# Re-timing the second FFN's routing and statistics, its row loads and dispatch, and adding warm-up matmuls before each FFN

A Trainium2 kernel in raw Bass, reviewed for correctness before it was run.

## The reference

~~~python
import numpy as np
import jax
import jax.numpy as jnp
def _softmax(x, axis=-1):
    return jax.nn.softmax(x, axis=axis)
def _gelu(x):
    return jax.nn.gelu(x, approximate=True)
def _silu(x):
    return jax.nn.silu(x)
def _sigmoid(x):
    return jax.nn.sigmoid(x)
def _layernorm(x, axis=-1, eps=1e-05):
    m = jnp.mean(x, axis=axis, keepdims=True)
    v = jnp.var(x, axis=axis, keepdims=True)
    return (x - m) / jnp.sqrt(v + eps)
def _scatter_add(tgt, idx, src, axis=0):
    return tgt.at[idx].add(src)
def _segment_sum(src, seg, n):
    return jax.ops.segment_sum(src, seg, n)
kernel_name = 'mk_macaron_d1_jaxref_r8_d5aca3'
def setup_inputs(seed: int=0):
    np.random.seed(seed)
    _w = jnp.asarray
    def _L0_attn_setup():
        import jax, jax.numpy as jnp
        import numpy as np
        EMBED = 128
        HEADS = 16
        HDIM = EMBED // HEADS
        B, S = (4, 512)
        key = jax.random.key(seed)
        ks = jax.random.split(key, 11)
        scale = 1.0 / np.sqrt(EMBED)
        def lin(k):
            return jax.random.uniform(k, (EMBED, EMBED), jnp.float32, -scale, scale)
        def bias(k):
            return jax.random.uniform(k, (EMBED,), jnp.float32, -scale, scale)
        return {'x': jax.random.normal(ks[0], (B, S, EMBED), jnp.float32), 'Wq': lin(ks[1]), 'bq': bias(ks[2]), 'Wk': lin(ks[3]), 'bk': bias(ks[4]), 'Wv': lin(ks[5]), 'bv': bias(ks[6]), 'Wg': lin(ks[7]), 'bg': bias(ks[8]), 'Wo': lin(ks[9]), 'bo': bias(ks[10])}
    _L0_attn_in = _L0_attn_setup()
    def _L0_ffn_setup():
        import jax, jax.numpy as jnp
        import numpy as np
        B, T, D, F, E = (4, 256, 128, 512, 8)
        key = jax.random.key(seed)
        k = jax.random.split(key, 7)
        x = jax.random.normal(k[0], (B, T, D), dtype=jnp.float32)
        wr = jax.random.normal(k[1], (D,), dtype=jnp.float32)
        br = jnp.zeros((), dtype=jnp.float32)
        W1 = jax.random.normal(k[2], (E, D, F), dtype=jnp.float32) * 0.02
        b1 = jnp.zeros((E, F), dtype=jnp.float32)
        W2 = jax.random.normal(k[3], (E, F, D), dtype=jnp.float32) * 0.02
        b2 = jnp.zeros((E, D), dtype=jnp.float32)
        return {'x': x, 'wr': wr, 'br': br, 'W1': W1, 'b1': b1, 'W2': W2, 'b2': b2}
    _L0_ffn_in = _L0_ffn_setup()
    _d = {'L0_attn_x': _L0_attn_in['x'], 'L0_attn_Wq': _L0_attn_in['Wq'], 'L0_attn_bq': _L0_attn_in['bq'], 'L0_attn_Wk': _L0_attn_in['Wk'], 'L0_attn_bk': _L0_attn_in['bk'], 'L0_attn_Wv': _L0_attn_in['Wv'], 'L0_attn_bv': _L0_attn_in['bv'], 'L0_attn_Wg': _L0_attn_in['Wg'], 'L0_attn_bg': _L0_attn_in['bg'], 'L0_attn_Wo': _L0_attn_in['Wo'], 'L0_attn_bo': _L0_attn_in['bo'], 'L0_ffn_wr': _L0_ffn_in['wr'], 'L0_ffn_br': _L0_ffn_in['br'], 'L0_ffn_W1': _L0_ffn_in['W1'], 'L0_ffn_b1': _L0_ffn_in['b1'], 'L0_ffn_W2': _L0_ffn_in['W2'], 'L0_ffn_b2': _L0_ffn_in['b2']}
    _x0 = _d['L0_attn_x']
    _d['L0_attn_x'] = jax.random.normal(jax.random.fold_in(jax.random.key(seed), 1), (8, 256, 128), dtype=_x0.dtype)
    del _x0
    return _d
def reference(L0_attn_x, L0_attn_Wq, L0_attn_bq, L0_attn_Wk, L0_attn_bk, L0_attn_Wv, L0_attn_bv, L0_attn_Wg, L0_attn_bg, L0_attn_Wo, L0_attn_bo, L0_ffn_wr, L0_ffn_br, L0_ffn_W1, L0_ffn_b1, L0_ffn_W2, L0_ffn_b2):
    def _L0_attn_ref(x, Wq, bq, Wk, bk, Wv, bv, Wg, bg, Wo, bo):
        import jax, jax.numpy as jnp
        import numpy as np
        EMBED = 128
        HEADS = 16
        HDIM = EMBED // HEADS
        B, S = (4, 512)
        b, s, _ = x.shape
        def split_heads(t):
            return t.reshape(b, s, HEADS, HDIM).transpose(0, 2, 1, 3)
        q = split_heads(x @ Wq + bq)
        k = split_heads(x @ Wk + bk)
        v = split_heads(x @ Wv + bv)
        q = jax.nn.elu(q) + 1.0
        k = jax.nn.elu(k) + 1.0
        kv = jnp.einsum('bhsd,bhse->bhde', k, v)
        attn = jnp.einsum('bhsd,bhde->bhse', q, kv)
        attn = attn.transpose(0, 2, 1, 3).reshape(b, s, EMBED)
        gate = jax.nn.sigmoid(x @ Wg + bg)
        out = gate * attn @ Wo + bo
        return out
    def _L0_ffn_ref(x, wr, br, W1, b1, W2, b2):
        import jax, jax.numpy as jnp
        import numpy as np
        B, T, D, F, E = (4, 256, 128, 512, 8)
        keys = jnp.einsum('btd,d->bt', x, wr) + br
        expert_idx = jnp.mod(jnp.floor(keys).astype(jnp.int32), W1.shape[0])
        out = jnp.zeros_like(x)
        for e in range(W1.shape[0]):
            h = jax.nn.relu(jnp.einsum('btd,df->btf', x, W1[e]) + b1[e])
            y = jnp.einsum('btf,fd->btd', h, W2[e]) + b2[e]
            out = jnp.where((expert_idx == e)[..., None], y, out)
        return out
    x = L0_attn_x
    x = x + 0.5 * _L0_ffn_ref(_layernorm(x, axis=-1), L0_ffn_wr, L0_ffn_br, L0_ffn_W1, L0_ffn_b1, L0_ffn_W2, L0_ffn_b2)
    x = x + _L0_attn_ref(_layernorm(x, axis=-1), L0_attn_Wq, L0_attn_bq, L0_attn_Wk, L0_attn_bk, L0_attn_Wv, L0_attn_bv, L0_attn_Wg, L0_attn_bg, L0_attn_Wo, L0_attn_bo)
    x = x + 0.5 * _L0_ffn_ref(_layernorm(x, axis=-1), L0_ffn_wr, L0_ffn_br, L0_ffn_W1, L0_ffn_b1, L0_ffn_W2, L0_ffn_b2)
    return x
_drawn_inputs = setup_inputs
def setup_inputs(seed=0):
    import zlib
    import numpy as np
    out = dict(_drawn_inputs(seed))
    spreads = {'L0_ffn_b1': (0.0, 0.1), 'L0_ffn_b2': (0.0, 0.1)}
    factors = {'L0_attn_bq': 4.332, 'L0_attn_bk': 3.913, 'L0_attn_bo': 47.369, 'L0_ffn_W1': 2.799}
    for name, (base, spread) in spreads.items():
        noise = np.random.default_rng([zlib.crc32(name.encode()), seed]).standard_normal(out[name].shape)
        drawn = base * np.exp(spread * noise) if base else spread * noise
        out[name] = jnp.asarray(drawn.astype(out[name].dtype))
    for name, factor in factors.items():
        out[name] = (out[name] * factor).astype(out[name].dtype)
    return out
~~~

## The kernel before

This version passed the check below.

Parts that the change does not touch are left out, as marked.

~~~python
from contextlib import ExitStack
import numpy as np
import concourse.bass as bass
from concourse import mybir
FP32, FP16, BF16 = mybir.dt.float32, mybir.dt.float16, mybir.dt.bfloat16
I32, U32 = mybir.dt.int32, mybir.dt.uint32
ALU = mybir.AluOpType
ACT = mybir.ActivationFunctionType
AX = mybir.AxisListType
P = 128
B, S, D = 8, 256, 128
E, F = 8, 512
TOKENS = B * S
TT = TOKENS // P
FC = F // P
NX = TT - 1
NT = E + NX
HT = TT // 2
PARTS = ((0, 0, TT), (1, 0, HT), (1, HT, TT))
PER_BATCH = S // P
HEAD = 8
EPS = 1e-5
GROUPS = 4
GT = TT // GROUPS
ID, ROW, WIDE = D, D + 4, D + 4 + D
WIDTH = (ROW, WIDE)
NSCALE = 4096.0
WTOP = 2.0 ** 14
HSCALE = 2.0 ** -19
HUNIT = HSCALE * NSCALE
HALF = F // 2
W1H, W1L, W2H, W2L = (k * F for k in range(4))
B1, B2, BLOCK = 4 * HALF, 4 * HALF + FC, 4 * HALF + FC + D
STAGED = 2 * E * F // BLOCK
SPARED = 7 * TT * D // 2 // BLOCK
RING = STAGED + SPARED
XIN = 15
FIRST_ROWS = 10
YB = 10
AHEAD = 2
def build(nc, x_d, wq_d, bq_d, wk_d, bk_d, wv_d, bv_d, wg_d, bg_d, wo_d, bo_d,
          wr_d, br_d, w1_d, b1_d, w2_d, b2_d, out_d, sorted_d, y_d):
    ctx = ExitStack()
    with ctx:
        def sb(name, shape, dt=FP32):
            return ctx.enter_context(nc.sbuf_tensor(name, shape, dt))
        def ps(name, shape, dt=FP32):
            return ctx.enter_context(nc.psum_tensor(name, shape, dt))
        def sem(name):
            return ctx.enter_context(nc.semaphore(name))
        def fp16_view(t, n):
            return t[:].rearrange("p n w -> p (n w)").bitcast(FP16).rearrange("p (n w) -> p n w", n=n)
        norm = sb("norm", [P, TT, D])
        yin = sb("yin", [P, TT, D])
# ... lines 55 to 86 left out
        rfl, rex = sb("rfl", [P, TT], I32), sb("rex", [P, TT], I32)
        onehot = sb("onehot", [P, E * TT], BF16)
        tot, scan, pre, rank = sb("tot", [P, E * TT]), sb("scan", [P, E * TT]), sb("pre", [P, E * TT]), sb("rank", [P, E * TT])
        beyond, newer0, newer, slot0, slot1, slot2, slot3 = (
            sb(n, [P, E * TT]) for n in ("beyond", "newer0", "newer", "slot0", "slot1", "slot2", "slot3"))
        cnt, cnti, extra, extra_end = sb("cnt", [P, E]), sb("cnti", [P, E], I32), sb("extra", [P, E], I32), sb("extra_end", [P, E])
        adj0, adj, newer_from = sb("adj0", [P, E]), sb("adj", [P, E]), sb("newer_from", [P, E])
        cnt2, cnt3, rank_base0, rank_base, extra_end2 = (sb(n, [P, E]) for n in ("cnt2", "cnt3", "rank_base0", "rank_base", "extra_end2"))
        extra2 = sb("extra2", [P, E], I32)
        end0, added_end, adj20, adj2a, adj2 = (sb(n, [P, E]) for n in ("end0", "added_end", "adj20", "adj2a", "adj2"))
        posf, pos = sb("posf", [P, TT]), sb("pos", [P, TT], I32)
        past, tef, te0, tef2 = sb("past", [P, NX, E]), sb("tef", [P, NX]), sb("te0", [P, NX]), sb("tef2", [P, NX])
        te = sb("te", [P, 2, NX], I32)
        wsum, wmax, wmaxt, wdiag = sb("wsum", [P, 2, E // 2]), sb("wmax", [P, 4]), sb("wmaxt", [4, 1]), sb("wdiag", [4, 4])
        gmax, sexp, sinv, sup = sb("gmax", [P, 4]), sb("sexp", [P, 4]), sb("sinv", [P, 4]), sb("sup", [P, 4])
        cy, ca, cg, s1h = sb("cy", [P, 1]), sb("ca", [P, 1]), sb("cg", [P, 1]), sb("s1h", [P, 1])
        xin = sb("xin", [P, XIN, WIDE])
        xin16 = fp16_view(xin, XIN)
        xt = sb("xt", [P, 3, 2, P], FP16)
        h32 = sb("h32", [P, 3, FC, P])
        hh, hl = sb("hh", [P, 3, FC, P], FP16), sb("hl", [P, 3, FC, P], FP16)
        ybuf = sb("ybuf", [P, YB, D])
        nh2, nl2 = sb("nh2", [P, 2, PER_BATCH, D], FP16), sb("nl2", [P, 2, PER_BATCH, D], FP16)
        nt_sb = sb("nt_sb", [P, 2, 2, S], FP16)
        pair = lambda k: spare[:, 2 * S * k:2 * S * (k + 1)].rearrange("p (b n) -> p b n", b=2)
        qe, qr, qm, qt, gt, gat = (pair(k) for k in range(6))
        ke, kk = (pair(k).rearrange("p b (t n) -> p b t n", t=PER_BATCH) for k in (6, 7))
# ... lines 114 to 140 left out
        L = [{n: sem(f"f{f}_{n}") for n in ("xt_done", "xt_copied", "h_done", "relu_done", "y_added",
# ... lines 142 to 150 left out
        kv1_ready, ke_ready, k_ready = sem("kv1_ready"), sem("ke_ready"), sem("k_ready")
        kvh_done, kvm_ready, at_done, gated_ready = sem("kvh_done"), sem("kvm_ready"), sem("at_done"), sem("gated_ready")
        o_done, x2_ready = sem("o_done"), sem("x2_ready")
        block = ctx.enter_context(nc.Block())
        x_v = x_d.rearrange("b (h p) d -> p (b h) d", p=P)
        out_v = out_d.rearrange("b (h p) d -> p (b h) d", p=P)
        group = lambda i: slice(GT * i, GT * i + GT)
        NORM1 = [(0, 2), (2, 2), (4, 4), (8, 4), (12, 4)]
        ROOTS = [(0, 0, TT)] + [(1, t, m) for t, m in NORM1] \
            + [(2, 0, HT), (2, HT, HT // 2), (2, HT + HT // 2, HT // 2)]
        FIRST1, FIRST2 = 1, 1 + len(NORM1)
        norm1_of = lambda t: next(g for g, (t0, m) in enumerate(NORM1) if t0 <= t < t0 + m)
        TURNS = B + 2
        HALF_TURN = B // 2 + 2
        def tile_weights(t):
            if t < E:
                return blocks16[:, t], blocks[:, t]
            w = ring[(t - E) % RING]
            return w.bitcast(FP16), w
        def moved(f, k, total, places):
            return 16 * (f * len(range(k % places, total, places)) + k // places + 1)
        @block.sync
        def _(sp):
# ... lines 174 to 200 left out
            def ffn_loads(f):
# ... lines 202 to 208 left out
                def rows_in(t):
                    if t >= XIN:
                        sp.wait_ge(s["xt_done"], t - XIN + 1)
                        sp.wait_ge(stored[(t - XIN) % YB], moved(f, t - XIN, NT, YB))
                    sp.dma_start(xin[:, t % XIN, 0:WIDTH[f]], sorted_d[f][t * P:(t + 1) * P, :]).then_inc(xin_ready[t % XIN], 16)
                sp.wait_ge(routed, (1, 4)[f])
                early = 2 if f else 0
                for x in range(early):
                    weights(x)
                for p, (g, t0, t1) in enumerate(PARTS):
                    if g == f:
                        sp.wait_ge(dispatched[p], 16 * (t1 - t0))
                for t in range(FIRST_ROWS):
                    rows_in(t)
                if f == 0:
                    sp.wait_ge(w_low, E)
                t = FIRST_ROWS
                for x in range(early, NX):
                    weights(x)
                    if t < NT:
                        rows_in(t)
                        t += 1
                for t in range(t, NT):
                    rows_in(t)
                for t in range(NT - YB, NT):
                    sp.wait_ge(stored[t % YB], moved(f, t, NT, YB))
            ffn_loads(0)
            for i, (t, m) in enumerate(NORM1):
                sp.dma_start(yin[:, t:t + m, :], y_d.rearrange("(t p) d -> p t d", p=P)[:, t:t + m, :]
                             ).then_inc(y_in[i], 16)
            fill(1)
            ffn_loads(1)
        @block.gpsimd
        def _(pool):
            n = [0]
            G = nc.gpsimd
# ... lines 245 to 274 left out
            def root(k):
                ln, t, m = ROOTS[k]
                pool.wait_ge(var_ready, k + 1)
                G.tensor_tensor(rs0[ln][:, t:t + m], var[ln][:, t:t + m], minus_half[:, t:t + m], ALU.pow
                                ).then_inc(pow_ready, 1)
            def row_lows(b):
                pool.wait_ge(row_high, B + b + 1)
                v = slice(PER_BATCH * b, PER_BATCH * (b + 1))
                G.tensor_tensor(rows16[:, v, D:2 * D], norm[:, v, :], rows16[:, v, 0:D],
                                ALU.subtract).then_inc(row_low[1], 1)
            def dispatch(p):
                f, t0, t1 = PARTS[p]
                pool.wait_ge(filled[f], 16)
                pool.wait_ge(routed, p + 1)
                for j in range(t0, t1):
                    pool.wait_ge(row_low[p], (j - t0) // PER_BATCH + 1)
                    G.indirect_dma_start(
                        sorted_d[f], bass.IndirectOffsetOnAxis(ap=pos[:, j:j + 1].bitcast(U32), axis=0),
                        rows[:, j, 0:WIDTH[f]], None).then_inc(dispatched[p], 16)
            def collect(f, t):
                s, u = L[f], t % YB
                pool.wait_ge(s[("y_evac", "y_added")[f]], t + 1)
                G.indirect_dma_start(
                    (y_d, out_d.rearrange("b s d -> (b s) d"))[f],
                    bass.IndirectOffsetOnAxis(ap=xin[:, t % XIN, ID:ID + 1].bitcast(U32), axis=0),
                    ybuf[:, u, :], None, bounds_check=TOKENS - 1, oob_is_err=False).then_inc(stored[u], 16)
            def attention_lows(b):
# ... lines 302 to 304 left out
                G.tensor_tensor(nl2[:, b % 2], norm[:, PER_BATCH * b:PER_BATCH * (b + 1), :], nh2[:, b % 2],
                                ALU.subtract).then_inc(n2_low, 1)
            root(0)
            dispatch(0)
# ... lines 309 to 315 left out
            for i in range(TURNS):
                if i == HALF_TURN:
                    root(FIRST2)
                if i < B:
                    k = i % 2
                    pool.wait_ge(qe_ready, i + 1)
                    G.tensor_scalar(qm[:, k], qe[:, k], 1.0, None, ALU.min).then_inc(qm_ready, 1)
                    pool.wait_ge(qm_ready, i + 1)
                    if i >= 2:
# ... lines 325 to 330 left out
                if i < B:
                    v = slice(PER_BATCH * i, PER_BATCH * (i + 1))
                    pool.wait_ge(x1_ready, norm1_of(PER_BATCH * i) + 1)
                    G.tensor_tensor(x1bo[:, v, :], xres[:, v, :],
                                    bob[:].rearrange("p (a n) -> p a n", a=1).to_broadcast([P, PER_BATCH, D]),
                                    ALU.add).then_inc(x1bo_ready, 1)
                if i == HALF_TURN + 2:
                    for b in range(B // 2):
                        row_lows(b)
            root(FIRST2 + 1)
            root(FIRST2 + 2)
            dispatch(1)
            dispatch(2)
            for t in range(NT):
                collect(1, t)
        @block.scalar
        def _(act):
            A = nc.scalar
            def normalise(ln, b, done):
                for j in range(PER_BATCH * b, PER_BATCH * (b + 1)):
                    ins = A.activation(norm[:, j, :], xres[:, j, :], ACT.Identity, bias=shift[ln][:, j:j + 1],
                                       scale=rstd[ln][:, j:j + 1])
                ins.then_inc(normed, 1)
                act.wait_ge(normed, done)
            def row_highs(f, b):
                normalise(2 * f, b, (2 * B if f else 0) + b + 1)
                v = slice(PER_BATCH * b, PER_BATCH * (b + 1))
                A.activation(rows16[:, v, 0:D], norm[:, v, :], ACT.Copy).then_inc(row_high, 1)
            def weight_sum(i, k):
# ... lines 360 to 408 left out
            def attention_highs(b):
                act.wait_ge(rstd_ready, FIRST1 + 1 + norm1_of(PER_BATCH * b))
                normalise(1, b, B + b + 1)
                if b >= 2:
# ... lines 413 to 425 left out
            for i in range(TURNS):
# ... lines 427 to 447 left out
                if i == HALF_TURN + 1:
                    act.wait_ge(rstd_ready, FIRST2 + 1)
                    row_highs(1, 0)
                if i == HALF_TURN + 2:
                    for b in range(1, B // 2):
                        row_highs(1, b)
            for b in range(B // 2, B):
                act.wait_ge(rstd_ready, FIRST2 + 2)
                row_highs(1, b)
            ffn(1)
        @block.tensor
        def _(pe):
            MM, T = nc.tensor.matmul, nc.tensor.transpose
            def split_matmul(out, whi, wlo, xhi, xlo):
                MM(out, whi, xhi, start=True, stop=False)
                MM(out, whi, xlo, start=False, stop=False)
                return MM(out, wlo, xhi, start=False, stop=True)
            def rank_tokens(p):
                pe.wait_ge(onehot_ready, p + 1)
                n = E * (PARTS[p][2] - PARTS[p][1])
                MM(r_ps[:, 1, 0:n], ones16[:], onehot[:, 0:n], start=True, stop=True)
                MM(r_ps[:, 0, 0:n], before[:], onehot[:, 0:n], start=True, stop=True).then_inc(ranked, 1)
            def ffn(f):
                s = L[f]
                def turn(t):
                    pe.wait_ge(xin_ready[t % XIN], moved(f, t, NT, XIN))
                    if t >= 2:
                        pe.wait_ge(s["xt_copied"], t - 1)
                    for a in range(2):
                        ins = T(xt_ps[t % 2][:, a, :], xin16[:, t % XIN, a * D:(a + 1) * D], ident16[:])
                    ins.then_inc(s["xt_done"], 1)
                def first(t):
                    w, _ = tile_weights(t)
                    pe.wait_ge(s["xt_copied"], t + 1)
                    if t >= 3:
                        pe.wait_ge(s["relu_done"], t - 2)
                    if t < E:
                        if f == 0:
                            pe.wait_ge(w_low, t + 1)
                    else:
                        x = t - E
                        pe.wait_ge(block_ready[x % RING], moved(f, x, NX, RING))
                    for c in range(FC):
                        hi, lo = (w[:, o + c * P:o + (c + 1) * P] for o in (W1H, W1L))
                        ins = split_matmul(h_ps[t % 3][:, c, :], hi, lo, xt[:, t % 3, 0, :], xt[:, t % 3, 1, :])
                    ins.then_inc(s["h_done"], 1)
                def second(t):
                    w, _ = tile_weights(t)
                    pe.wait_ge(s["hl_done"], t + 1)
                    if t >= 2:
                        pe.wait_ge(s["y_evac"], t - 1)
                    out = y_ps[t % 2]
                    for c in range(FC):
# ... lines 501 to 506 left out
                for t in range(AHEAD):
                    turn(t + 1)
                    first(t)
                for t in range(NT):
                    if t + AHEAD + 1 < NT:
                        turn(t + AHEAD + 1)
                    if t + AHEAD < NT:
                        first(t + AHEAD)
                    second(t)
            pe.wait_ge(consts_done, 1)
            rank_tokens(0)
            pe.wait_ge(b1_in, 16)
            T(b1_ps, b1raw[:], ident32[0:E * FC, 0:E * FC]).then_inc(b1_turned, 1)
            pe.wait_ge(wmax_ready, 1)
            T(wmax_ps, wmax[:], ident32[:]).then_inc(wmax_turned, 1)
            pe.wait_ge(wdiag_ready, 1)
            MM(gmax_ps, ones32[0:4, :], wdiag[:], start=True, stop=True).then_inc(wmax_spread, 1)
            ffn(0)
            def turn_batch(b):
                pe.wait_ge(n2_high, b + 1)
                pe.wait_ge(n2_low, b + 1)
                if b >= 1:
                    pe.wait_ge(nt_copied, b)
                for j in range(PER_BATCH):
                    for a, src in enumerate((nh2, nl2)):
                        ins = T(nt_ps[:, a, j * P:(j + 1) * P], src[:, b % 2, j, :], ident16[:])
                ins.then_inc(nt_done, 1)
            def project(b):
                k = b % 2
                pe.wait_ge(nt_copied, b + 1)
                if b >= 1:
                    pe.wait_ge(qe_ready, b)
                split_matmul(q_ps, wah[:, 0, :], wal[:, 0, :], nt_sb[:, k, 0, :], nt_sb[:, k, 1, :]).then_inc(q_done, 1)
                if b >= 1:
                    pe.wait_ge(kv1_ready, b)
                kvh, kvl = (w[:, 2:4, :].rearrange("p a n -> p (a n)") for w in (wah, wal))
                for j in range(PER_BATCH):
# ... lines 544 to 549 left out
                if b >= 1:
                    pe.wait_ge(g_ready, b)
                split_matmul(g_ps, wah[:, 1, :], wal[:, 1, :], nt_sb[:, k, 0, :], nt_sb[:, k, 1, :]).then_inc(g_done, 1)
            def keys_values(b):
                k = b % 2
                pe.wait_ge(k_ready, b + 1)
                if b >= 1:
                    pe.wait_ge(kvm_ready, b)
                for j in range(PER_BATCH):
                    ins = MM(kvh_ps, kk[:, k, j, :], kv1[:, k, j, 1, :], start=(j == 0), stop=(j == PER_BATCH - 1))
                ins.then_inc(kvh_done, 1)
            def attend(b):
                k = b % 2
                pe.wait_ge(kvm_ready, b + 1)
                pe.wait_ge(q_ready, b + 1)
                if b >= 1:
                    pe.wait_ge(gated_ready, b)
                MM(at_ps, kvm[:, k], qt[:, k], start=True, stop=True).then_inc(at_done, 1)
            def project_out(b):
                k = b % 2
                pe.wait_ge(gated_ready, b + 1)
                if b >= 1:
                    pe.wait_ge(x2_ready, b)
                for j in range(PER_BATCH):
                    ins = MM(o_ps[:, j, :], gat[:, k, j * P:(j + 1) * P], wo[:], start=True, stop=True)
                ins.then_inc(o_done, 1)
            turn_batch(0)
            pe.wait_ge(wa_ready, 1)
            for i in range(TURNS):
                if i < B:
                    project(i)
                if i + 1 < B:
                    turn_batch(i + 1)
                if 0 <= i - 1 < B:
                    keys_values(i - 1)
                if i == HALF_TURN + 2:
                    rank_tokens(1)
                if 0 <= i - 2 < B:
                    project_out(i - 2)
                if 0 <= i - 1 < B:
                    attend(i - 1)
            rank_tokens(2)
            ffn(1)
        @block.vector
        def _(dve):
            n = [0]
            V = nc.vector
            def step(ins):
                n[0] += 1
                ins.then_inc(dve_step, 1)
                dve.wait_ge(dve_step, n[0])
            def signal(ins):
                n[0] += 1
                ins.then_inc(dve_step, 1)
                return n[0]
            def tile_stats(ln, t, m):
                for j in range(t, t + m):
                    ins = V.bn_stats(stats[ln][:, j, :], xres[:, j, :])
                return ins
            def tile_dots(t, m):
                for j in range(t, t + m):
                    ins = V.tensor_tensor_reduce(out=norm[:, j, :], in0=xres[:, j, :], in1=wrb[:], scale=1.0,
                                                 scalar=0.0, op0=ALU.mult, op1=ALU.add, accum_out=dots[:, j:j + 1])
                return ins
            def variance(ln, t, m):
                for j in range(t, t + m):
                    ins = V.bn_aggr(mv[ln][:, j, :], stats[ln][:, j, :])
                step(ins)
                V.tensor_scalar(var[ln][:, t:t + m], mv[ln][:, t:t + m, 1], EPS, None, ALU.add).then_inc(var_ready, 1)
                V.tensor_scalar(varh[ln][:, t:t + m], mv[ln][:, t:t + m, 1], EPS, -0.5 * NSCALE, ALU.add, ALU.mult)
            def inverse_root_levels(k, pieces=1):
                ln, t, _ = ROOTS[k]
                v = slice(t, t + sum(m for _, _, m in ROOTS[k:k + pieces]))
                dve.wait_ge(pow_ready, k + pieces)
                n = signal(V.tensor_tensor(rsq[ln][:, v], rs0[ln][:, v], rs0[ln][:, v], ALU.mult))
                yield
                dve.wait_ge(dve_step, n)
                n = signal(V.tensor_tensor(varh[ln][:, v], rsq[ln][:, v], varh[ln][:, v], ALU.mult))
                yield
                dve.wait_ge(dve_step, n)
                n = signal(V.scalar_tensor_tensor(rstd[ln][:, v], varh[ln][:, v], 1.5 * NSCALE, rs0[ln][:, v], ALU.add, ALU.mult))
                yield
                dve.wait_ge(dve_step, n)
                V.scalar_tensor_tensor(shift[ln][:, v], mv[ln][:, v, 0], -1.0, rstd[ln][:, v], ALU.mult, ALU.mult
                                       ).then_inc(rstd_ready, 1)
                yield
# ... lines 636 to 653 left out
            def route_experts(p):
# ... lines 655 to 657 left out
                yield
                dve.wait_ge(dve_step, n)
                V.tensor_scalar(rki[:, v], rgt[:, v], -1.0 / NSCALE, brb[:, 0:1], ALU.mult, ALU.add)
                n = signal(V.tensor_scalar(rk[:, v], rgt[:, v], -1.0 / NSCALE, brb[:, 0:1], ALU.mult, ALU.add))
                yield
                dve.wait_ge(dve_step, n)
                n = signal(V.tensor_tensor(rgt[:, v], rki[:, v], rk[:, v], ALU.is_gt))
                yield
                dve.wait_ge(dve_step, n)
                n = signal(V.tensor_tensor(rfl[:, v], rki[:, v], rgt[:, v], ALU.subtract))
                yield
                dve.wait_ge(dve_step, n)
                n = signal(V.tensor_scalar(rex[:, v], rfl[:, v], E - 1, None, ALU.bitwise_and))
                yield
                dve.wait_ge(dve_step, n)
                V.tensor_tensor(by_expert(onehot, p), rex[:, v].rearrange("p (a t) -> p a t", a=1).to_broadcast([P, E, m]),
                                expert_no[:, :, 0:m], ALU.is_equal).then_inc(onehot_ready, 1)
                yield
            def route_first(p):
# ... lines 677 to 682 left out
                yield
                dve.wait_ge(dve_step, k)
                V.tensor_tensor(pre[:, 0:n], scan[:, 0:n], tot[:, 0:n], ALU.subtract)
                k = signal(V.tensor_scalar(cnti[:], cnt[:], float(P), -1.0, ALU.max, ALU.add))
                yield
                dve.wait_ge(dve_step, k)
                V.tensor_tensor(by_expert(rank, p), by_expert(pre, p), by_expert(pre, p)[:, :, 0:1].to_broadcast([P, E, m]),
                                ALU.subtract)
                k = signal(V.tensor_scalar(extra[:], cnti[:], 7, None, ALU.logical_shift_right))
                yield
                dve.wait_ge(dve_step, k)
                V.tensor_tensor(rank[:, 0:n], rank[:, 0:n], r_ps[:, 0, 0:n], ALU.add)
                k = signal(V.tensor_tensor_scan(extra_end[:], ones32[:, 0:E], extra[:], 0.0, ALU.mult, ALU.add))
                yield
                dve.wait_ge(dve_step, k)
                V.tensor_tensor(by_expert(slot0, p), by_expert(rank, p), first_slot[:, :, 0:m], ALU.add)
                V.tensor_tensor(past[:], extra_no[:], extra_end[:].rearrange("p (a e) -> p a e", a=1).to_broadcast([P, NX, E]),
                                ALU.is_ge)
                k = signal(V.tensor_tensor(adj0[:], extra_end[:], extra[:], ALU.subtract))
                yield
                dve.wait_ge(dve_step, k)
                k = signal(V.scalar_tensor_tensor(adj[:], adj0[:], float(P), extra_base[:], ALU.mult, ALU.add))
                yield
                dve.wait_ge(dve_step, k)
                k = signal(V.scalar_tensor_tensor(by_expert(beyond, p), by_expert(rank, p), float(P), spread(adj[:], p),
                                                  ALU.is_ge, ALU.mult))
                yield
                dve.wait_ge(dve_step, k)
                V.tensor_reduce(tef[:], past[:], AX.X, ALU.add)
                k = signal(V.tensor_tensor(slot1[:, 0:n], slot0[:, 0:n], beyond[:, 0:n], ALU.add))
                yield
                dve.wait_ge(dve_step, k)
                k = signal(V.tensor_tensor(slot3[:, 0:n], slot1[:, 0:n], onehot[:, 0:n], ALU.mult))
                if p == 0:
                    V.tensor_scalar(te[:, f], tef[:], float(E - 1), None, ALU.min)
                yield
                dve.wait_ge(dve_step, k)
                k = signal(V.tensor_reduce(posf[:, 0:m], by_expert(slot3, p).rearrange("p e t -> p t e"), AX.X, ALU.add))
                yield
                dve.wait_ge(dve_step, k)
                V.tensor_copy(pos[:, t0:t1], posf[:, 0:m]).then_inc(routed, 1)
                if p == 1:
                    V.tensor_scalar(newer_from[:], extra[:], float(P), float(P), ALU.mult, ALU.add)
                    V.scalar_tensor_tensor(te0[:], past[:, :, E - 1], -float(E), tef[:], ALU.mult, ALU.add)
                    step(V.tensor_scalar(end0[:], extra_end[:], -1.0, extra_end[:, E - 1:E], ALU.mult, ALU.add))
                    step(V.tensor_tensor(adj20[:], end0[:], adj0[:], ALU.subtract))
                    step(V.tensor_scalar(adj20[:], adj20[:], float(P), None, ALU.mult))
                yield
            def route_second(p):
                f, t0, t1 = PARTS[p]
                n, m = E * (t1 - t0), t1 - t0
                column = lambda a: a.rearrange("p (e o) -> p e o", o=1)
                dve.wait_ge(ranked, p + 1)
                V.tensor_tensor_scan(scan[:, 0:n], ones32[:, 0:n], r_ps[:, 1, 0:n], 0.0, ALU.mult, ALU.add)
                V.tensor_copy(tot[:, 0:n], r_ps[:, 1, 0:n])
                step(V.tensor_reduce(cnt2[:], by_expert(r_ps[:, 1], p), AX.X, ALU.add))
                V.tensor_tensor(rank_base0[:], cnt[:], by_expert(tot, p)[:, :, 0], ALU.add)
                V.tensor_tensor(slot1[:, 0:n], scan[:, 0:n], tot[:, 0:n], ALU.subtract)
                step(V.tensor_tensor(cnt3[:], cnt2[:], cnt[:], ALU.add))
                V.tensor_tensor(rank_base[:], by_expert(scan, p)[:, :, 0], rank_base0[:], ALU.subtract)
                V.tensor_tensor(rank[:, 0:n], slot1[:, 0:n], r_ps[:, 0, 0:n], ALU.add)
                step(V.tensor_scalar(cnti[:], cnt3[:], float(P), -1.0, ALU.max, ALU.add))
                V.tensor_tensor(by_expert(rank, p), by_expert(rank, p), spread(rank_base[:], p), ALU.subtract)
                step(V.tensor_scalar(extra2[:], cnti[:], 7, None, ALU.logical_shift_right))
                V.scalar_tensor_tensor(by_expert(beyond, p), by_expert(rank, p), float(P), spread(adj[:], p), ALU.is_ge, ALU.mult)
                step(V.tensor_tensor_scan(extra_end2[:], ones32[:, 0:E], extra2[:], 0.0, ALU.mult, ALU.add))
                V.tensor_tensor(by_expert(newer0, p), by_expert(rank, p), spread(newer_from[:], p), ALU.is_ge)
                step(V.tensor_tensor(adj2a[:], extra_end2[:], extra2[:], ALU.subtract))
                V.tensor_tensor(by_expert(slot0, p), by_expert(rank, p), first_slot[:, :, 0:m], ALU.add)
# ... lines 752 to 757 left out
                step(V.tensor_reduce(posf[:, 0:m], by_expert(slot3, p).rearrange("p e t -> p t e"), AX.X, ALU.add))
                V.tensor_copy(pos[:, t0:t1], posf[:, 0:m]).then_inc(routed, 1)
                for b in range(B // 2, B):
                    row_lows(1, b)
# ... lines 762 to 764 left out
                step(V.tensor_tensor(tef2[:], tef[:], te0[:], ALU.add))
                V.tensor_scalar(te[:, f], tef2[:], float(E - 1), None, ALU.min).then_inc(routed, 1)
            def route(levels):
                for _ in levels:
                    pass
# ... lines 770 to 797 left out
            def ffn(f):
# ... lines 799 to 808 left out
                def hidden_low(t):
                    k = t % 3
                    dve.wait_ge(s["hh_done"], t + 1)
                    V.tensor_tensor(hl[:, k], h32[:, k], hh[:, k], ALU.subtract).then_inc(s["hl_done"], 1)
                def output(t):
                    u = t % YB
                    dve.wait_ge(s["y_done"], t + 1)
                    if t >= YB:
                        dve.wait_ge(stored[u], moved(f, t - YB, NT, YB))
                    _, w = tile_weights(t)
                    V.scalar_tensor_tensor(ybuf[:, u, :], y_ps[t % 2], cy[:, 0:1], w[:, B2:B2 + D],
                                           ALU.mult, ALU.add).then_inc(s["y_evac"], 1)
                def add_x2(t):
                    dve.wait_ge(s["y_evac"], t + 1)
                    dve.wait_ge(xin_ready[t % XIN], moved(f, t, NT, XIN))
                    V.tensor_tensor(ybuf[:, t % YB, :], ybuf[:, t % YB, :], xin[:, t % XIN, ROW:WIDE], ALU.add
                                    ).then_inc(s["y_added"], 1)
# ... lines 826 to 890 left out
            attention_input(2)
            inverse_root(FIRST1 + 1)
            SIDE = {0: inverse_root_levels(FIRST1 + 2), 1: inverse_root_levels(FIRST1 + 3),
                    3: inverse_root_levels(FIRST1 + 4)}
            side = iter(())
            for i in range(TURNS):
                b, c, d = i - 1, i - 2, i - 3
                if i == 0:
                    next(SIDE[0], None)
                if 0 <= d < B:
                    dve.wait_ge(x2_ready, d + 1)
                    ins = tile_stats(2, PER_BATCH * d, PER_BATCH)
                    if i < TURNS - 1:
                        ins = tile_dots(PER_BATCH * d, PER_BATCH)
                    if i in (HALF_TURN, HALF_TURN + 2):
                        step(ins)
                    if i == HALF_TURN:
                        variance(2, 0, HT)
                        raw_key(1)
                if i < B:
                    k = i % 2
                    dve.wait_ge(kv_done, i + 1)
                    if i >= 2:
                        dve.wait_ge(kvh_done, i - 1)
                    for j in range(PER_BATCH):
                        ins = V.scalar_tensor_tensor(kv1[:, k, j].rearrange("p a n -> p (a n)"),
                                                     kv_ps[:, j].rearrange("p a n -> p (a n)"), ca[:, 0:1], bkv2,
                                                     ALU.mult, ALU.add)
                    ins.then_inc(kv1_ready, 1)
                side = SIDE.get(i, side)
                if i < TURNS - 1:
                    next(side, None)
                if 0 <= b < B:
                    k = b % 2
                    dve.wait_ge(kvh_done, b + 1)
                    if b >= 2:
                        dve.wait_ge(at_done, b - 1)
                    V.tensor_tensor(kvm[:, k], kvh_ps, headmask[:], ALU.mult).then_inc(kvm_ready, 1)
                if i < TURNS - 1:
                    next(side, None)
                if 0 <= c < B:
                    v = slice(PER_BATCH * c, PER_BATCH * (c + 1))
                    dve.wait_ge(o_done, c + 1)
                    dve.wait_ge(x1bo_ready, c + 1)
                    V.tensor_tensor(xres[:, v, :], o_ps, x1bo[:, v, :], ALU.add).then_inc(x2_ready, 1)
                if i == HALF_TURN:
                    side = first_half_routing()
                next(side, None)
                if i < B:
                    k = i % 2
                    dve.wait_ge(ke_ready, i + 1)
                    V.scalar_tensor_tensor(kk[:, k], ke[:, k], 1.0, kv1[:, k, :, 0, :], ALU.min, ALU.max
                                           ).then_inc(k_ready, 1)
                next(side, None)
                if 0 <= b < B:
                    k = b % 2
                    dve.wait_ge(at_done, b + 1)
                    dve.wait_ge(g_ready, b + 1)
                    if b >= 2:
                        dve.wait_ge(o_done, b - 1)
                    V.scalar_tensor_tensor(gat[:, k], gt[:, k], 1.0, at_ps, ALU.add, ALU.mult).then_inc(gated_ready, 1)
                if i == HALF_TURN + 2:
                    variance(2, HT, HT // 2)
                    for _ in range(4):
                        next(side, None)
                if i in (0, 2):
                    attention_input(3 + i // 2)
                next(side, None)
            dve.wait_ge(x2_ready, B)
            step(tile_stats(2, TT - PER_BATCH, PER_BATCH))
            variance(2, HT + HT // 2, HT // 2)
            tile_dots(TT - 2 * PER_BATCH, 2 * PER_BATCH)
            route(side)
            raw_key(2)
            inverse_root(FIRST2 + 1, pieces=2)
            dve.wait_ge(rstd_ready, FIRST2 + 2)
            route(route_experts(2))
            route_second(2)
            ffn(1)
    return nc
_INS = ["L0_attn_x", "L0_attn_Wq", "L0_attn_bq", "L0_attn_Wk", "L0_attn_bk", "L0_attn_Wv", "L0_attn_bv",
        "L0_attn_Wg", "L0_attn_bg", "L0_attn_Wo", "L0_attn_bo", "L0_ffn_wr", "L0_ffn_br", "L0_ffn_W1",
        "L0_ffn_b1", "L0_ffn_W2", "L0_ffn_b2"]
def kernel(**inputs):
# ... lines 975 to 978 left out
    for name in _INS:
# ... lines 980 to 983 left out
        args.append(nc.dram_tensor(f"in_{name}", a.shape, mybir.dt.from_np(a.dtype), kind="ExternalInput").ap())
    out = nc.dram_tensor("out", (B, S, D), FP32, kind="ExternalOutput").ap()
    sorted_rows = [nc.dram_tensor(f"sorted{f}", (NT * P, WIDTH[f]), FP32, kind="Internal").ap() for f in range(2)]
    y = nc.dram_tensor("y", (TOKENS, D), FP32, kind="Internal").ap()
# ... lines 988 to 991 left out
~~~

## The change

The change shortens the stretch between the attention block and the second FFN. Layernorm statistics of the last batches are aggregated inside the attention turns, the final root covers only the last batch, first-half routing is advanced sooner, and one first-half row tile is scattered before the last root. The sync queue loads two row tiles per weight block late in the second FFN. Forty dummy matmuls keep TensorE clocked up before each FFN, the second burst being timed by the progress of the row scatter.

~~~diff
--- before.py
+++ after.py
@@ -34,9 +34,9 @@
 STAGED = 2 * E * F // BLOCK
 SPARED = 7 * TT * D // 2 // BLOCK
 RING = STAGED + SPARED
 XIN = 15
-FIRST_ROWS = 10
+FIRST_ROWS = 9
 YB = 10
 AHEAD = 2
 def build(nc, x_d, wq_d, bq_d, wk_d, bk_d, wv_d, bv_d, wg_d, bg_d, wo_d, bo_d,
           wr_d, br_d, w1_d, b1_d, w2_d, b2_d, out_d, sorted_d, y_d):
@@ -92,9 +92,9 @@
         cnt, cnti, extra, extra_end = sb("cnt", [P, E]), sb("cnti", [P, E], I32), sb("extra", [P, E], I32), sb("extra_end", [P, E])
         adj0, adj, newer_from = sb("adj0", [P, E]), sb("adj", [P, E]), sb("newer_from", [P, E])
         cnt2, cnt3, rank_base0, rank_base, extra_end2 = (sb(n, [P, E]) for n in ("cnt2", "cnt3", "rank_base0", "rank_base", "extra_end2"))
         extra2 = sb("extra2", [P, E], I32)
-        end0, added_end, adj20, adj2a, adj2 = (sb(n, [P, E]) for n in ("end0", "added_end", "adj20", "adj2a", "adj2"))
+        end0, added_end, adj21, adj20, adj2a, adj2 = (sb(n, [P, E]) for n in ("end0", "added_end", "adj21", "adj20", "adj2a", "adj2"))
         posf, pos = sb("posf", [P, TT]), sb("pos", [P, TT], I32)
         past, tef, te0, tef2 = sb("past", [P, NX, E]), sb("tef", [P, NX]), sb("te0", [P, NX]), sb("tef2", [P, NX])
         te = sb("te", [P, 2, NX], I32)
         wsum, wmax, wmaxt, wdiag = sb("wsum", [P, 2, E // 2]), sb("wmax", [P, 4]), sb("wmaxt", [4, 1]), sb("wdiag", [4, 4])
@@ -156,9 +156,9 @@
         out_v = out_d.rearrange("b (h p) d -> p (b h) d", p=P)
         group = lambda i: slice(GT * i, GT * i + GT)
         NORM1 = [(0, 2), (2, 2), (4, 4), (8, 4), (12, 4)]
         ROOTS = [(0, 0, TT)] + [(1, t, m) for t, m in NORM1] \
-            + [(2, 0, HT), (2, HT, HT // 2), (2, HT + HT // 2, HT // 2)]
+            + [(2, 0, HT), (2, HT, HT - PER_BATCH), (2, TT - PER_BATCH, PER_BATCH)]
         FIRST1, FIRST2 = 1, 1 + len(NORM1)
         norm1_of = lambda t: next(g for g, (t0, m) in enumerate(NORM1) if t0 <= t < t0 + m)
         TURNS = B + 2
         HALF_TURN = B // 2 + 2
@@ -224,11 +224,12 @@
                     sp.wait_ge(w_low, E)
                 t = FIRST_ROWS
                 for x in range(early, NX):
                     weights(x)
-                    if t < NT:
+                    for t in range(t, min(t + (2 if f and x >= 7 else 1), NT)):
                         rows_in(t)
-                        t += 1
+                    t += 1
+                t = min(t, NT)
                 for t in range(t, NT):
                     rows_in(t)
                 for t in range(NT - YB, NT):
                     sp.wait_ge(stored[t % YB], moved(f, t, NT, YB))
@@ -281,13 +282,13 @@
                 pool.wait_ge(row_high, B + b + 1)
                 v = slice(PER_BATCH * b, PER_BATCH * (b + 1))
                 G.tensor_tensor(rows16[:, v, D:2 * D], norm[:, v, :], rows16[:, v, 0:D],
                                 ALU.subtract).then_inc(row_low[1], 1)
-            def dispatch(p):
+            def dispatch(p, first=0, last=TT):
                 f, t0, t1 = PARTS[p]
                 pool.wait_ge(filled[f], 16)
                 pool.wait_ge(routed, p + 1)
-                for j in range(t0, t1):
+                for j in range(t0 + first, min(t0 + last, t1)):
                     pool.wait_ge(row_low[p], (j - t0) // PER_BATCH + 1)
                     G.indirect_dma_start(
                         sorted_d[f], bass.IndirectOffsetOnAxis(ap=pos[:, j:j + 1].bitcast(U32), axis=0),
                         rows[:, j, 0:WIDTH[f]], None).then_inc(dispatched[p], 16)
@@ -337,10 +338,11 @@
                 if i == HALF_TURN + 2:
                     for b in range(B // 2):
                         row_lows(b)
             root(FIRST2 + 1)
+            dispatch(1, 0, 1)
             root(FIRST2 + 2)
-            dispatch(1)
+            dispatch(1, 1)
             dispatch(2)
             for t in range(NT):
                 collect(1, t)
         @block.scalar
@@ -461,8 +463,11 @@
             def split_matmul(out, whi, wlo, xhi, xlo):
                 MM(out, whi, xhi, start=True, stop=False)
                 MM(out, whi, xlo, start=False, stop=False)
                 return MM(out, wlo, xhi, start=False, stop=True)
+            def run_warm(n):
+                for _ in range(n):
+                    MM(bank[3][:, 0:P], before[:], ones16[:], start=True, stop=True)
             def rank_tokens(p):
                 pe.wait_ge(onehot_ready, p + 1)
                 n = E * (PARTS[p][2] - PARTS[p][1])
                 MM(r_ps[:, 1, 0:n], ones16[:], onehot[:, 0:n], start=True, stop=True)
@@ -520,8 +525,9 @@
             pe.wait_ge(wmax_ready, 1)
             T(wmax_ps, wmax[:], ident32[:]).then_inc(wmax_turned, 1)
             pe.wait_ge(wdiag_ready, 1)
             MM(gmax_ps, ones32[0:4, :], wdiag[:], start=True, stop=True).then_inc(wmax_spread, 1)
+            run_warm(40)
             ffn(0)
             def turn_batch(b):
                 pe.wait_ge(n2_high, b + 1)
                 pe.wait_ge(n2_low, b + 1)
@@ -588,8 +594,10 @@
                     project_out(i - 2)
                 if 0 <= i - 1 < B:
                     attend(i - 1)
             rank_tokens(2)
+            pe.wait_ge(dispatched[2], 16 * 6)
+            run_warm(40)
             ffn(1)
         @block.vector
         def _(dve):
             n = [0]
@@ -610,14 +618,18 @@
                 for j in range(t, t + m):
                     ins = V.tensor_tensor_reduce(out=norm[:, j, :], in0=xres[:, j, :], in1=wrb[:], scale=1.0,
                                                  scalar=0.0, op0=ALU.mult, op1=ALU.add, accum_out=dots[:, j:j + 1])
                 return ins
-            def variance(ln, t, m):
+            def aggregate(ln, t, m):
                 for j in range(t, t + m):
                     ins = V.bn_aggr(mv[ln][:, j, :], stats[ln][:, j, :])
-                step(ins)
+                return ins
+            def add_eps(ln, t, m):
                 V.tensor_scalar(var[ln][:, t:t + m], mv[ln][:, t:t + m, 1], EPS, None, ALU.add).then_inc(var_ready, 1)
                 V.tensor_scalar(varh[ln][:, t:t + m], mv[ln][:, t:t + m, 1], EPS, -0.5 * NSCALE, ALU.add, ALU.mult)
+            def variance(ln, t, m):
+                step(aggregate(ln, t, m))
+                add_eps(ln, t, m)
             def inverse_root_levels(k, pieces=1):
                 ln, t, _ = ROOTS[k]
                 v = slice(t, t + sum(m for _, _, m in ROOTS[k:k + pieces]))
                 dve.wait_ge(pow_ready, k + pieces)
@@ -720,19 +732,18 @@
                 k = signal(V.tensor_reduce(posf[:, 0:m], by_expert(slot3, p).rearrange("p e t -> p t e"), AX.X, ALU.add))
                 yield
                 dve.wait_ge(dve_step, k)
                 V.tensor_copy(pos[:, t0:t1], posf[:, 0:m]).then_inc(routed, 1)
-                if p == 1:
-                    V.tensor_scalar(newer_from[:], extra[:], float(P), float(P), ALU.mult, ALU.add)
-                    V.scalar_tensor_tensor(te0[:], past[:, :, E - 1], -float(E), tef[:], ALU.mult, ALU.add)
-                    step(V.tensor_scalar(end0[:], extra_end[:], -1.0, extra_end[:, E - 1:E], ALU.mult, ALU.add))
-                    step(V.tensor_tensor(adj20[:], end0[:], adj0[:], ALU.subtract))
-                    step(V.tensor_scalar(adj20[:], adj20[:], float(P), None, ALU.mult))
-                yield
+                yield
+            def second_bases():
+                V.tensor_scalar(newer_from[:], extra[:], float(P), float(P), ALU.mult, ALU.add)
+                step(V.tensor_scalar(end0[:], extra_end[:], -1.0, extra_end[:, E - 1:E], ALU.mult, ALU.add))
+                V.scalar_tensor_tensor(te0[:], past[:, :, E - 1], -float(E), tef[:], ALU.mult, ALU.add)
+                step(V.tensor_tensor(adj21[:], end0[:], adj0[:], ALU.subtract))
+                V.tensor_scalar(adj20[:], adj21[:], float(P), None, ALU.mult)
             def route_second(p):
                 f, t0, t1 = PARTS[p]
                 n, m = E * (t1 - t0), t1 - t0
-                column = lambda a: a.rearrange("p (e o) -> p e o", o=1)
                 dve.wait_ge(ranked, p + 1)
                 V.tensor_tensor_scan(scan[:, 0:n], ones32[:, 0:n], r_ps[:, 1, 0:n], 0.0, ALU.mult, ALU.add)
                 V.tensor_copy(tot[:, 0:n], r_ps[:, 1, 0:n])
                 step(V.tensor_reduce(cnt2[:], by_expert(r_ps[:, 1], p), AX.X, ALU.add))
@@ -896,17 +907,19 @@
             for i in range(TURNS):
                 b, c, d = i - 1, i - 2, i - 3
                 if i == 0:
                     next(SIDE[0], None)
-                if 0 <= d < B:
+                if 0 <= d < B - 2:
+                    if d >= 1 and i != HALF_TURN + 1:
+                        dve.wait_ge(dve_step, stats_of)
+                        aggregate(2, PER_BATCH * (d - 1), PER_BATCH)
                     dve.wait_ge(x2_ready, d + 1)
-                    ins = tile_stats(2, PER_BATCH * d, PER_BATCH)
-                    if i < TURNS - 1:
-                        ins = tile_dots(PER_BATCH * d, PER_BATCH)
-                    if i in (HALF_TURN, HALF_TURN + 2):
-                        step(ins)
+                    stats_of = signal(tile_stats(2, PER_BATCH * d, PER_BATCH))
+                    ins = tile_dots(PER_BATCH * d, PER_BATCH)
                     if i == HALF_TURN:
-                        variance(2, 0, HT)
+                        dve.wait_ge(dve_step, stats_of)
+                        step(aggregate(2, PER_BATCH * d, PER_BATCH))
+                        add_eps(2, 0, HT)
                         raw_key(1)
                 if i < B:
                     k = i % 2
                     dve.wait_ge(kv_done, i + 1)
@@ -925,9 +938,9 @@
                     dve.wait_ge(kvh_done, b + 1)
                     if b >= 2:
                         dve.wait_ge(at_done, b - 1)
                     V.tensor_tensor(kvm[:, k], kvh_ps, headmask[:], ALU.mult).then_inc(kvm_ready, 1)
-                if i < TURNS - 1:
+                for _ in range(4 if i == TURNS - 2 else i < TURNS - 1):
                     next(side, None)
                 if 0 <= c < B:
                     v = slice(PER_BATCH * c, PER_BATCH * (c + 1))
                     dve.wait_ge(o_done, c + 1)
@@ -948,20 +961,32 @@
                     dve.wait_ge(g_ready, b + 1)
                     if b >= 2:
                         dve.wait_ge(o_done, b - 1)
                     V.scalar_tensor_tensor(gat[:, k], gt[:, k], 1.0, at_ps, ALU.add, ALU.mult).then_inc(gated_ready, 1)
-                if i == HALF_TURN + 2:
-                    variance(2, HT, HT // 2)
-                    for _ in range(4):
-                        next(side, None)
+                if i == TURNS - 2:
+                    dve.wait_ge(dve_step, stats_of)
+                    dve.wait_ge(x2_ready, B - 1)
+                    aggregate(2, PER_BATCH * d, PER_BATCH)
+                    stats_of = signal(tile_stats(2, PER_BATCH * (d + 1), PER_BATCH))
+                    next(side, None)
+                    dve.wait_ge(dve_step, stats_of)
+                    ins = signal(aggregate(2, PER_BATCH * (d + 1), PER_BATCH))
+                    next(side, None)
+                    dve.wait_ge(dve_step, ins)
+                    add_eps(2, HT, HT - PER_BATCH)
+                    next(side, None)
                 if i in (0, 2):
                     attention_input(3 + i // 2)
                 next(side, None)
+            if 1:
+                route(side)
             dve.wait_ge(x2_ready, B)
             step(tile_stats(2, TT - PER_BATCH, PER_BATCH))
-            variance(2, HT + HT // 2, HT // 2)
+            variance(2, TT - PER_BATCH, PER_BATCH)
+            if 0:
+                route(side)
             tile_dots(TT - 2 * PER_BATCH, 2 * PER_BATCH)
-            route(side)
+            second_bases()
             raw_key(2)
             inverse_root(FIRST2 + 1, pieces=2)
             dve.wait_ge(rstd_ready, FIRST2 + 2)
             route(route_experts(2))
~~~

## The check

The check is the build for the chip, then a run in the instruction-level simulator with its race detector on. The run must end, and the outputs must be finite and agree with the reference within bounds. The ways it can end:

A. it passes
B. a data race: two accesses to the same memory (SBUF, PSUM or DRAM) that nothing orders, a PSUM bank conflict among them
C. a semaphore race: a wait that different increments can meet, or an increment or clear that is not ordered with a wait and can change what the wait sees
D. deadlock or hang: instructions wait on each other for ever, whether the build finds the cycle, the simulator stops, or the run times out
E. NaN or inf turns up in an output or on the way
F. wrong values: finite, but they differ from the reference by more than the check allows
G. a read of memory that was never written or still holds another tile's data, or an access out of bounds
H. the build refuses the kernel: no space, an operand or instruction that the hardware rules do not allow, or a check of the builder such as low-precision accumulation
I. the chip stops the program with an error

## The review, before the run

**Row loads (sync).** With `FIRST_ROWS = 9`, FFN 0 loads rows 9..22 at x=0..13. FFN 1 loads rows 9..13 at x=2..6, then 14..22 in pairs at x=7..11. The `t += 1` after an empty range overshoots, but `t = min(t, NT)` repairs it, so each row is loaded once. Row 15 waits for the store of tile 0, which needs only `first(2)` in FFN 0 or `first(3)` in FFN 1, and resident weights. Row 22 waits for tile 7, whose `first(9)` in FFN 0 needs x=1, and `first(10)` in FFN 1 needs x=2. There is no cycle.

**Statistics (vector).**
- i=4, 5 and 6 aggregate tiles 0-1, 2-3 and 4-5, and i=6 also does 6-7 before `add_eps(2, 0, HT)`.
- i=7 skips the aggregate because 6-7 are already done.
- i=8 does 8-9, then 10-11 and 12-13, then `add_eps(2, HT, HT - PER_BATCH)`.
- Tiles 14-15 follow the loop.

Every aggregate in turns 4 to 8 waits on `stats_of`, and x2 for tiles 12-13 (`x2_ready` 7) is issued earlier in turn 8. `var_ready` reaches 7, 8 and 9, matching `root(k)`. The merged slice 8..16 waits for `pow_ready` 9.

**Generator advances.** If `first_half_routing` is the root levels (4 steps), `route_experts` (6) and `route_first` (11), `onehot_ready` 2 comes at advance 10. That falls after `kvm` in turn 8 and before the wait on `o_done` 7. PE's `rank_tokens(1)` precedes `project_out(6)`, so this order is required and holds. Advance 11 needs `ranked` 2. PE can deliver it, since `k_ready` 8 and `kvm_ready` 7 were issued in turn 7. `range(False)` and `range(True)` are legal.

**`second_bases`.** It runs after `route(side)`, so its inputs exist. Its steps also order `tile_dots` before `raw_key(2)`. `adj20` has no step of its own, but later steps cover it before `route_second` uses it. `column` is removed; its visible neighbours use `spread`.

**Dispatch (gpsimd).** `dispatch(1, 0, 1)` plus `dispatch(1, 1)` gives eight DMAs and 128 increments, as SP expects. `routed` 2 is reached before DVE needs `pow_ready` 9, so splitting around `root(FIRST2 + 2)` makes no loop.

**Warm-up matmuls.** Operands are ready after `consts_done`, and the shape is 128×128 in one bank. Bank 3's other names are out of sight. Before FFN 0, a concurrent reader of `b1_ps`, `gmax_ps` or `r_ps` would matter if one of them lived there. Before FFN 1, `rank_tokens(2)` already orders PE after the attention readers.

**Least trusted: `pe.wait_ge(dispatched[2], 16 * 6)`.** `dispatch(2)` issues eight indirect DMAs, j=8..15, each adding 16 to this one semaphore. Nothing between issues waits for an earlier completion; only `row_low` gates them. Their increments are therefore unordered among themselves, and 96 can be met by any six of eight, or by partial counts from all of them.

The Trainium skill's DMA page says completion is not FIFO per issuing engine. It also says DMAs in flight that share a semaphore make intermediate values ambiguous, and asks for one semaphore per in-flight slot.

Every other DMA wait in view respects this. `xin_ready[t % XIN]`, `stored[u]` and `block_ready[x % RING]` are per slot, `y_in[i]` is per piece, and SP waits on `dispatched` only at the full count. This partial wait is new. No data hangs on it, since SP still waits for 128 before loading rows, so values should be right. A detector that checks semaphores still sees a wait that different increments can satisfy. The wait closes only if the simulator treats same-queue DMAs as completing in order, and no line of code establishes that.

**Numerics.** The formulas are unchanged, and `adj21` only replaces an in-place multiply.

Chances: A 30%, B 8%, C 52%, D 4%, E 1%, F 2%, G 1%, H 2%, I 0%.

Forecast: C

## The result

The version failed with a semaphore race.

~~~text
SemaphoreRace: PE (I-2860) waits for semaphore $147 dispatched2 >= 96, which can be met by Pool (I-1006) (incremented it to 16), Pool (I-1010) (incremented it to 32), Pool (I-1014) (incremented it to 48), Pool (I-1018) (incremented it to 64), Pool (I-1022) (incremented it to 80), Pool (I-1026) (incremented it to 96) and also by Pool (I-1014) (incremented it to 48), Pool (I-1018) (incremented it to 64), Pool (I-1022) (incremented it to 80), Pool (I-1026) (incremented it to 96), Pool (I-1030) (incremented it to 112), Pool (I-1034) (incremented it to 128): on hardware the wait may pass after either.
~~~

## The repair

A later version passed the same check. Against the failing version:

~~~diff
--- before.py
+++ after.py
@@ -460,50 +460,58 @@
         @block.tensor
         def _(pe):
             MM, T = nc.tensor.matmul, nc.tensor.transpose
             def split_matmul(out, whi, wlo, xhi, xlo):
                 MM(out, whi, xhi, start=True, stop=False)
                 MM(out, whi, xlo, start=False, stop=False)
                 return MM(out, wlo, xhi, start=False, stop=True)
             def run_warm(n):
                 for _ in range(n):
-                    MM(bank[3][:, 0:P], before[:], ones16[:], start=True, stop=True)
+                    MM(bank[3][:], ident16[:], blocks16[:, 0, W1H:W1H + F], start=True, stop=True)
             def rank_tokens(p):
                 pe.wait_ge(onehot_ready, p + 1)
                 n = E * (PARTS[p][2] - PARTS[p][1])
                 MM(r_ps[:, 1, 0:n], ones16[:], onehot[:, 0:n], start=True, stop=True)
                 MM(r_ps[:, 0, 0:n], before[:], onehot[:, 0:n], start=True, stop=True).then_inc(ranked, 1)
             def ffn(f):
                 s = L[f]
+                ex = {}
+                pe.wait_ge(routed, (1, 4)[f])
                 def turn(t):
                     pe.wait_ge(xin_ready[t % XIN], moved(f, t, NT, XIN))
                     if t >= 2:
                         pe.wait_ge(s["xt_copied"], t - 1)
                     for a in range(2):
                         ins = T(xt_ps[t % 2][:, a, :], xin16[:, t % XIN, a * D:(a + 1) * D], ident16[:])
                     ins.then_inc(s["xt_done"], 1)
                 def first(t):
                     w, _ = tile_weights(t)
+                    if t >= E:
+                        e = pe.value_load(te[0:1, f, t - E:t - E + 1], min_val=0, max_val=E - 1)
+                        ex[t] = e
+                        w = blocks16[:, bass.ds(e, 1), :].rearrange("p a w -> p (a w)")
                     pe.wait_ge(s["xt_copied"], t + 1)
                     if t >= 3:
                         pe.wait_ge(s["relu_done"], t - 2)
                     if t < E:
                         if f == 0:
                             pe.wait_ge(w_low, t + 1)
                     else:
                         x = t - E
                         pe.wait_ge(block_ready[x % RING], moved(f, x, NX, RING))
                     for c in range(FC):
                         hi, lo = (w[:, o + c * P:o + (c + 1) * P] for o in (W1H, W1L))
                         ins = split_matmul(h_ps[t % 3][:, c, :], hi, lo, xt[:, t % 3, 0, :], xt[:, t % 3, 1, :])
                     ins.then_inc(s["h_done"], 1)
                 def second(t):
                     w, _ = tile_weights(t)
+                    if t >= E:
+                        w = blocks16[:, bass.ds(ex[t], 1), :].rearrange("p a w -> p (a w)")
                     pe.wait_ge(s["hl_done"], t + 1)
                     if t >= 2:
                         pe.wait_ge(s["y_evac"], t - 1)
                     out = y_ps[t % 2]
                     for c in range(FC):
                         hi, lo = (w[:, o + c * D:o + (c + 1) * D] for o in (W2H, W2L))
                         MM(out, hh[:, t % 3, c, :], hi, start=(c == 0), stop=False)
                         MM(out, hh[:, t % 3, c, :], lo, start=False, stop=False)
                         ins = MM(out, hl[:, t % 3, c, :], hi, start=False, stop=(c == FC - 1))
@@ -520,19 +528,20 @@
                     second(t)
             pe.wait_ge(consts_done, 1)
             rank_tokens(0)
             pe.wait_ge(b1_in, 16)
             T(b1_ps, b1raw[:], ident32[0:E * FC, 0:E * FC]).then_inc(b1_turned, 1)
             pe.wait_ge(wmax_ready, 1)
             T(wmax_ps, wmax[:], ident32[:]).then_inc(wmax_turned, 1)
             pe.wait_ge(wdiag_ready, 1)
             MM(gmax_ps, ones32[0:4, :], wdiag[:], start=True, stop=True).then_inc(wmax_spread, 1)
-            run_warm(40)
+            pe.wait_ge(w_low, 2)
+            run_warm(12)
             ffn(0)
             def turn_batch(b):
                 pe.wait_ge(n2_high, b + 1)
                 pe.wait_ge(n2_low, b + 1)
                 if b >= 1:
                     pe.wait_ge(nt_copied, b)
                 for j in range(PER_BATCH):
                     for a, src in enumerate((nh2, nl2)):
                         ins = T(nt_ps[:, a, j * P:(j + 1) * P], src[:, b % 2, j, :], ident16[:])
@@ -589,20 +598,20 @@
                 if 0 <= i - 1 < B:
                     keys_values(i - 1)
                 if i == HALF_TURN + 2:
                     rank_tokens(1)
                 if 0 <= i - 2 < B:
                     project_out(i - 2)
                 if 0 <= i - 1 < B:
                     attend(i - 1)
             rank_tokens(2)
-            pe.wait_ge(dispatched[2], 16 * 6)
-            run_warm(40)
+            pe.wait_ge(block_ready[0], moved(1, 0, NX, RING))
+            run_warm(14)
             ffn(1)
         @block.vector
         def _(dve):
             n = [0]
             V = nc.vector
             def step(ins):
                 n[0] += 1
                 ins.then_inc(dve_step, 1)
                 dve.wait_ge(dve_step, n[0])
~~~

## Which parts matter

Each of these was run through the same check:

- only the part of the repair at lines 469 to 469 (from `MM(bank[3][:, 0:P], before[:], ones16[:], start=True, stop=True)`) of the failing version: read memory that it had not written, or went out of bounds ("RuntimeError: Attempt to read data for sbuf tensor blocks (id: 11) accessed memory that's uninitialized")
- only the part of the repair at lines 477 to 477 (from `def turn(t):`) of the failing version: failed with a semaphore race, as before
- only the part of the repair at lines 529 to 529 (from `run_warm(40)`) of the failing version: failed with a semaphore race, as before
- only the part of the repair at lines 598 to 599 (from `pe.wait_ge(dispatched[2], 16 * 6)`) of the failing version: passed the check

## Why

**The fault.** One line that the change adds to TensorE's stream:

`pe.wait_ge(dispatched[2], 16 * 6)`

The semaphore is raised by `dispatch(2)`. `PARTS[2]` is `(1, HT, TT)`, which is tiles 8 to 15, so the loop issues eight indirect DMAs. Each ends in `.then_inc(dispatched[p], 16)`, for a total of 128. The only wait inside the loop is on `row_low[p]`, so no DMA is issued after waiting for the completion of an earlier one. All eight may be in flight together.

A threshold of 96 needs six increments of 16, and any six of the eight supply them. The tool prints two such sets. One runs from Pool I-1006 to I-1026, the first six. The other runs from I-1014 to I-1034, the last six. Values such as "incremented it to 48" are the counts that the simulated order gave. In the second set I-1006 and I-1010 are missing, so passing the wait does not say that those two have finished.

The sync queue waits on the same semaphore without this fault. It asks for `16 * (t1 - t0)`, which is 128, and only all eight increments together give that.

**The repair.** The part at lines 598 to 599, run alone, passed. It replaces the partial wait by `pe.wait_ge(block_ready[0], moved(1, 0, NX, RING))` and shortens the burst to `run_warm(14)`. The wait is what the tool objected to, so the wait is what cures it. A change of burst length leaves the partial wait in place and cannot answer the message, though the two lines were not run apart.

The new threshold counts out as follows. `BLOCK` is 1156, `STAGED` is 7, `SPARED` is 6, so `RING` is 13. With `NX` at 15, slot 0 serves blocks 0 and 13 in each FFN. The call gives 16 * (2 + 0 + 1) = 48: both loads of FFN 0 and the first load of FFN 1. `first` in FFN 1 already made this same wait for its first extra tile in the failing version. The semaphore belongs to one ring slot. The body of `weights` is left out, so the line that keeps the slot's next load back cannot be quoted; the passing run is the evidence for it.

This cures the race and does not merely hide it: the burst now starts on an event that one fixed set of increments defines. The event is a different one, namely the landing of a weight block and not the progress of the scatter. The matmuls read nothing from the scatter, and the run with this part passed.

**Lines that have nothing to do with it.**
- The new operands in `run_warm`, alone, read `blocks` before it was written. The repair also adds a wait on `w_low` before the first burst, which is the evident cover for that read; those two parts were not run together without the rest.
- The insertion before `turn` in `ffn`, alone, still raced.
- The shorter first burst with its wait on `w_low`, at line 529, alone, still raced.
- The `value_load` lines in `first` and `second` have no run of their own, and the passing part does without them.

**Not settled.** Waiting for the full 128 at the same place should also satisfy the tool, since it names one set of increments (not run). Whether either burst gains any time is not shown.

## On a chip

The wait could really pass early on a chip: the Trainium skill's DMA page says that completion is not FIFO and that, with several DMAs in flight on one semaphore, an intermediate count does not tell which data has landed. By the code shown this would only move the start of the warm-up burst, because `run_warm` reads `before` and `ones16` and the sync queue still waits for all 128 before it loads rows, so no wrong result is expected from it, as far as can be told with the other uses of `bank[3]` left out. No chip run is shown.

## The review in hindsight

The review was right and named the line. The deciding step was to count increments against the threshold and then to look for order among the increments: eight DMAs of 16, "Nothing between issues waits for an earlier completion", hence "96 can be met by any six of eight". That is the substance of the tool's message, which prints two of those sets of six.

It also separated the semaphore question from the data question. It saw that "No data hangs on it" and still did not let that close the suspicion, because the detector judges what can satisfy the wait and not what the wait protects. Comparing the line with the other DMA waits in view, which are per slot, per piece or at the full count, showed that the partial wait was the new pattern.

The 30% left for a pass rested on a simulator that might treat same-queue DMAs as completing in order. The review noted that no line of code establishes this, and the message shows that the checker does not assume it. No real flaw shows in the rest: with lines 598 to 599 replaced, the remaining changes passed the check.

## What to carry to other kernels

When a wait on a DMA semaphore is added, count every increment that can be in flight at that point and ask whether exactly one set of them reaches the threshold. A threshold below the total of several unordered DMAs fails this test, even where the wait is only a timing hint and no data depends on it. Candidates to put in its place, each to be put to the same test, are the full count and a semaphore that belongs to one slot with its loads ordered. Warm-up code also reads memory: give its operands the same readiness waits as real work, as the uninitialised read in the partial repair shows.
